# A change to a kernel

A Trainium2 kernel in raw Bass for eight cores. Each change is traced through the code before it is run; then its result is given, and at the end why.

## The inputs

From the reference program:

~~~python
kernel_name = 'mk_seq_preln_d1_jaxref_1024_645bd3'
def setup_inputs(seed: int = 0):
    np.random.seed(seed)
    _w = jnp.asarray
    def _L0_attn_setup():
        import jax, jax.numpy as jnp
        import numpy as np
        B, N, C, H = (4, 8192, 1024, 16)
        D = C // H
        key = jax.random.key(seed)
        k1, k2, k3 = jax.random.split(key, 3)
        scale_in = 1.0 / np.sqrt(C)
        return {'x': jax.random.normal(k1, (B, N, C), dtype=jnp.float32), 'w_qkv': jax.random.normal(k2, (C, 3 * C), dtype=jnp.float32) * scale_in, 'b_qkv': jnp.zeros((3 * C,), dtype=jnp.float32), 'w_proj': jax.random.normal(k3, (C, C), dtype=jnp.float32) * scale_in, 'b_proj': jnp.zeros((C,), dtype=jnp.float32)}
    _L0_attn_in = _L0_attn_setup()
    def _L0_ffn_setup():
        import jax, jax.numpy as jnp
        import numpy as np
        B, T, D, E, FF, K = (4, 1024, 1024, 8, 2048, 2)
        SINKHORN_ITERS = 3
        def _sinkhorn(log_alpha, iters=SINKHORN_ITERS):
            for _ in range(iters):
                log_alpha = log_alpha - jax.nn.logsumexp(log_alpha, axis=-1, keepdims=True)
                log_alpha = log_alpha - jax.nn.logsumexp(log_alpha, axis=-2, keepdims=True)
            gates = jnp.exp(log_alpha)
            return gates / (jnp.sum(gates, axis=-1, keepdims=True) + 1e-08)
        key = jax.random.key(seed)
        ks = jax.random.split(key, 7)
        scale = 0.02
        return {'x': jax.random.normal(ks[0], (B, T, D), dtype=jnp.float32), 'router_w': jax.random.normal(ks[1], (E, D), dtype=jnp.float32) * scale, 'router_b': jnp.zeros((E,), dtype=jnp.float32), 'temperature': jnp.ones((1,), dtype=jnp.float32) * 0.5, 'wg': jax.random.normal(ks[2], (E, D, FF), dtype=jnp.float32) * scale, 'wp': jax.random.normal(ks[3], (E, D, FF), dtype=jnp.float32) * scale, 'wo': jax.random.normal(ks[4], (E, FF, D), dtype=jnp.float32) * scale}
    _L0_ffn_in = _L0_ffn_setup()
    _d = {
        "L0_attn_x": _L0_attn_in["x"],
        "L0_attn_w_qkv": _L0_attn_in["w_qkv"],
        "L0_attn_b_qkv": _L0_attn_in["b_qkv"],
        "L0_attn_w_proj": _L0_attn_in["w_proj"],
        "L0_attn_b_proj": _L0_attn_in["b_proj"],
        "L0_ffn_router_w": _L0_ffn_in["router_w"],
        "L0_ffn_router_b": _L0_ffn_in["router_b"],
        "L0_ffn_temperature": _L0_ffn_in["temperature"],
        "L0_ffn_wg": _L0_ffn_in["wg"],
        "L0_ffn_wp": _L0_ffn_in["wp"],
        "L0_ffn_wo": _L0_ffn_in["wo"],
    }
    _x0 = _d["L0_attn_x"]
    _d["L0_attn_x"] = jax.random.normal(jax.random.fold_in(jax.random.key(seed), 1), (8, 4096, 1024), dtype=_x0.dtype)
    del _x0
    return _d
~~~

## The kernel

This version passes the check below. Parts that the changes do not touch are left out, as marked.

~~~python
import numpy as np
import ml_dtypes
from contextlib import ExitStack
import concourse.bass as bass
import concourse.mybir as mybir
from concourse.bass_utils import run_bass_kernel_spmd
F32 = mybir.dt.float32
BF16 = mybir.dt.bfloat16
U32 = mybir.dt.uint32
I32 = mybir.dt.int32
AF = mybir.ActivationFunctionType
ALU = mybir.AluOpType
AX = mybir.AxisListType
NTOK = 4096
DM = 1024
E = 8
FF = 2048
NSUB = NTOK // 128
EPS_LN = 1e-5
KVW = 65
NX = 71
N0 = 36
LEAD = 4
NP = 6
PIECE = 8192
SKIP = 1.0e6
SCRATCH = 4096
TOP = 229344
W1 = TOP - 2 * NP * PIECE
W0 = W1 - 2 * NP * PIECE
LO = 4224
WRK = W0 - 24576
A0 = TOP - 65536
R0 = TOP - 2 * 2 * PIECE
ORDER = sorted([(max(j, 2 * j - LEAD + 1), 0, j) for j in range(N0)]
               + [(min(LEAD + 2 * j, N0 + j), 1, j) for j in range(NX - N0)])
assert [o[0] for o in ORDER] == list(range(NX))
ORDER = [(st, j) for _, st, j in ORDER]
def column(x):
    st, j = ORDER[x]
    return N0 * st + j
def follower(x):
    st, j = ORDER[x]
    return j + 1 < (N0, NX - N0)[st]
# ... lines 45 to 66 left out
def build_program():
    nc = bass.Bass("TRN2", target_bir_lowering=False, dynamic_dma_scratch_size=SCRATCH)
    assert nc.sbuf_top == TOP, nc.sbuf_top
    x_d = nc.dram_tensor("x", [NTOK, DM], F32, kind="ExternalInput").ap()
    wqkv_d = nc.dram_tensor("w_qkv", [DM, 3 * DM], F32, kind="ExternalInput").ap()
    bqkv_d = nc.dram_tensor("b_qkv", [3 * DM], F32, kind="ExternalInput").ap()
    wproj_d = nc.dram_tensor("w_proj", [DM, DM], F32, kind="ExternalInput").ap()
    bproj_d = nc.dram_tensor("b_proj", [DM], F32, kind="ExternalInput").ap()
    rw_d = nc.dram_tensor("router_w", [E, DM], F32, kind="ExternalInput").ap()
    rb_d = nc.dram_tensor("router_b", [E], F32, kind="ExternalInput").ap()
    temp_d = nc.dram_tensor("temperature", [1], F32, kind="ExternalInput").ap()
    wall_d = [nc.dram_tensor(f"w_experts{q}", [E * 128, PIECE], F32, kind="ExternalInput").ap() for q in range(NP)]
    identb_d = nc.dram_tensor("identb", [128, 128], BF16, kind="ExternalInput").ap()
    cf_d = nc.dram_tensor("c_f32", [128, 184], F32, kind="ExternalInput").ap()
    cb_d = nc.dram_tensor("c_chunk", [128, 64], BF16, kind="ExternalInput").ap()
    cn_d = nc.dram_tensor("c_count", [128, 128], BF16, kind="ExternalInput").ap()
    cu_d = nc.dram_tensor("c_upper", [128, 128], BF16, kind="ExternalInput").ap()
    cl_d = nc.dram_tensor("c_totals", [128, 528], BF16, kind="ExternalInput").ap()
    out_d = nc.dram_tensor("out", [NTOK + 128, DM], F32, kind="ExternalOutput").ap()
    h2_d = nc.dram_tensor("h2_rows", [NTOK, DM], BF16, kind="Internal").ap()
    gate_d = nc.dram_tensor("gates", [NTOK * E, 1], F32, kind="Internal").ap()
    x_t = x_d.rearrange("(s p) d -> s p d", p=128)
    h2_t = h2_d.rearrange("(s p) d -> s p d", p=128)
    out_t = out_d.rearrange("(s p) d -> s p d", p=128)
    wall_t = [w.rearrange("(n p) c -> n p c", p=128) for w in wall_d]
    es = ExitStack()
    def man(name, shape, dt, off):
        return nc.alloc_sbuf_tensor_at(name, shape, dt, offset=off)
    class Region:
        def __init__(self, base, end):
            self.at, self.end = base, end
        def __call__(self, name, shape, dt=F32):
            size = (shape[1] * (4 if dt in (F32, U32, I32) else 2) + 31) // 32 * 32
            assert self.at + size <= self.end, (name, self.at + size - self.end)
            self.at += size
            return man(name, shape, dt, self.at - size)
    assert nc.sbuf_base <= LO
    keep = Region(LO, WRK)
    identb = keep("identb_s", [128, 128], BF16)
    kvbd = man("kvbd", [128, 8 * 2 * KVW], BF16, keep.at)
    idxW = keep("idxW", [128, NX], U32)
    idxT = keep("idxT", [128, NX], U32)
    idxS = keep("idxS", [128, NX], U32)
    idxG = keep("idxG", [128, NX], U32)
    gt = keep("gt", [128, NX])
    low = Region(WRK, WRK + 8192)
    cf = low("cf", [128, 184])
    cb = low("cb", [128, 64], BF16)
    cnum = low("cnum", [128, 128], BF16)
    cu = low("cu", [128, 128], BF16)
    cl = low("cl", [128, 528], BF16)
    rwT = low("rwT", [128, 8 * E], BF16)
    tmp1 = low("tmp1", [1, 4])
    rtA = low("rtA", [128, 2])
    rtemp = low("rtemp", [128, 1])
    rb_row = low("rb_row", [1, E], BF16)
    onesrow = low("onesrow", [1, 128], BF16)
    onesb = low("onesb", [128, 1], BF16)
    onesf = low("onesf", [128, 128])
    onescol = low("onescol", [128, 1])
    epsc = low("epsc", [128, 1])
    negone = low("negone", [128, 1])
    bq = low("bq", [128, 8])
    scores = low("scores", [128, 256])
    z16b = low("z16b", [128, 16])
    z16c = low("z16c", [128, 16])
    mv12 = [low(f"mv12{i}", [128, 12]) for i in range(2)]
    mv2 = [low(f"mv2{i}", [128, 2]) for i in range(2)]
    nmean = [low(f"nmean{i}", [128, 1]) for i in range(2)]
    lnv = low("lnv", [128, 1])
    rstd = low("rstd", [128, 1])
    nmr = low("nmr", [128, 1])
    rstd1 = low("rstd1", [128, 1])
    sk8 = low("sk8", [128, 8])
    sk8L = low("sk8L", [128, 8])
    mid = Region(WRK + 8192, WRK + 24576)
    acH = [mid(f"acH{i}", [128, DM], BF16) for i in range(2)]
    h2T = mid("h2T", [128, DM], BF16)
    ac_bf = mid("ac_bf", [128, DM], BF16)
    aT_bf = mid("aT_bf", [128, DM], BF16)
    bprojB = mid("bprojB", [128, DM])
    rws = mid("rws", [E, DM], BF16)
    ph1 = Region(W0, W0 + 8 * PIECE)
    wkv_sb = ph1("wkv_sb", [128, 8 * 2048], BF16)
    xt_sb = [ph1(f"xt{i}", [128, DM]) for i in range(2)]
    h1b = [ph1(f"h1b{i}", [128, DM], BF16) for i in range(2)]
    kb_bf = [ph1(f"kb{i}", [128, DM], BF16) for i in range(2)]
    vb_bf = [ph1(f"vb{i}", [128, 16 * KVW], BF16) for i in range(2)]
    kx = ph1("kx", [128, DM])
    ke = ph1("ke", [128, DM])
    ph2a = Region(W0, W0 + 4 * PIECE)
    q_sb = [ph2a(f"q{i}", [128, 8 * 512], BF16) for i in range(2)]
    qr = [ph2a(f"qr{i}", [128, 512]) for i in range(2)]
    qe = [ph2a(f"qe{i}", [128, 512]) for i in range(2)]
    ph2b = Region(W0 + 8 * PIECE, W1)
    wq_sb = ph2b("wq_sb", [128, 8 * DM], BF16)
    xt2_sb = [ph2b(f"xt2_{i}", [128, DM]) for i in range(4)]
    ph2 = Region(W1, A0)
    wproj_sb = ph2("wproj_sb", [128, 8 * DM], BF16)
    ph1b = Region(ph2.at, A0)
    bk1 = ph1b("bk1", [128, DM])
    bv = ph1b("bv", [128, DM])
    x1_sb = [ph2(f"x1_{i}", [128, DM]) for i in range(2)]
    base_sb = [ph2(f"base{i}", [128, DM]) for i in range(2)]
    h1T = man("h1T", [128, 8 * NTOK], BF16, A0)
    rou = Region(A0, TOP)
    cn = rou("cn", [128, 128 * 64], BF16)
    onehL = rou("onehL", [128, 128 * 64], BF16)
    onehX = rou("onehX", [128, 2 * NX * 64], BF16)
    exC = rou("exC", [128, NX * 7])
    exU, exE, exB, exP, tkR, tkF, tkM = (rou(n, [128, NX]) for n in ("exU", "exE", "exB", "exP", "tkR", "tkF", "tkM"))
    tab = rou("tab", [128, 2 * NX])
    wsel, skE, sk2, sel1, sel2, vslot = (rou(n, [128, 256]) for n in ("wsel", "skE", "sk2", "sel1", "sel2", "vslot"))
    skr = Region(WRK + 8192 + 4096, WRK + 24576)
    tslot, ntc = (skr(n, [128, 256]) for n in ("tslot", "ntc"))
    selb = skr("selb", [128, 256], BF16)
    totB = [skr(f"totB{i}", [128, 128], BF16) for i in range(2)]
    sk32, sk32b, sk32c, sk32d, sk32l = (skr(n, [128, 32]) for n in ("sk32", "sk32b", "sk32c", "sk32d", "sk32l"))
    tri = skr("tri", [128, 64])
    cnt, ntile, tend, tst = (low(n, [128, 8]) for n in ("cnt", "ntile", "tend", "tst"))
    tnc = low("tnc", [128, 4])
    slot = low("slot", [128, 64])
    sloti = low("sloti", [128, 64], I32)
    slotu = low("slotu", [128, 64], I32)
    uF, mF, wF = (low(n, [128, 64]) for n in ("uF", "mF", "wF"))
    loB = low("loB", [128, 64], BF16)
    xB = low("xB", [128, 64], BF16)
    wts = [man("wts0", [128, NP * PIECE], BF16, W0), man("wts1", [128, NP * PIECE], BF16, W1)]
    wrk = Region(WRK, W0)
    ysb = [wrk(f"ysb{i}", [128, DM]) for i in range(2)]
    rt = wrk("rt", [128, 512])
    th = [keep(f"th{i}", [128, 512], BF16) if i == 2 else wrk(f"th{i}", [128, 512], BF16) for i in range(3)]
    hgT = [wrk(f"hgT{i}", [128, DM], BF16) for i in range(2)]
    tT = wrk("tT", [128, FF], BF16)
    hg = [wrk(f"hg{i}", [128, DM], BF16) for i in range(2)]
    esp = ExitStack()
    def ps(name, shape, dt=F32):
        return esp.enter_context(nc.psum_tensor(name, shape, dt))
    p1kv = [ps(f"p1kv{i}", [128, 512]) for i in range(3)]
    p1tr = ps("p1tr", [128, DM], BF16)
    p1kvx = [ps(f"p1kvx{i}", [128, 4 * KVW]) for i in range(2)]
    p1q = ps("p1q", [128, 512])
    p2sc = ps("p2sc", [128, 256])
    esp.close()
    p2at = [ps(f"p2at{i}", [128, 6 * KVW]) for i in range(3)]
    p2tt = ps("p2tt", [128, DM], BF16)
    p2pr = [ps(f"p2pr{i}", [128, 512]) for i in range(2)]
    esp.close()
    psk = ps("psk", [128, 8])
    psTot = ps("psTot", [128, 2])
    psR = ps("psR", [128, 264])
    psTab = ps("psTab", [128, 2 * NX])
    esp.close()
    p3g = [ps(f"p3g{i}", [128, 512]) for i in range(2)]
    p3p = [ps(f"p3p{i}", [128, 512]) for i in range(2)]
    p3t = ps("p3t", [128, 512], BF16)
    p3h = ps("p3h", [128, DM], BF16)
    p3o = [ps(f"p3o{i}", [128, 512]) for i in range(2)]
    esp.close()
    def sem(name):
        return es.enter_context(nc.semaphore("s_" + name))
    s_init, s_wk, s_wv, s_wq, s_wproj, s_rw, s_brow, s_bk, s_bv, s_bq, s_bp, s_con = (
        sem(n) for n in ("init", "wk", "wv", "wq", "wproj", "rw", "brow", "bk", "bv", "bq", "bp", "con"))
    s_x = [sem("x0"), sem("x1")]
    s_xr = [sem(f"xr{i}") for i in range(4)]
    s_w = [[sem(f"w{b}{q}") for q in range(NP)] for b in range(2)]
    s_wi = [[sem(f"wi{b}{q}") for q in range(NP)] for b in range(2)]
    s_hg = [sem("hg0"), sem("hg1")]
    s_gt = [sem("gt0"), sem("gt1")]
    s_bst = [sem("bst0"), sem("bst1")]
    s_hst = [sem("hst0"), sem("hst1")]
    s_gst, s_add = sem("gst"), sem("add")
    s_cst, s_rwt, s_rwc = sem("cst"), sem("rwt"), sem("rwc")
    s_ln, s_h1, s_tp, s_tpf = (sem(n) for n in ("ln", "h1", "tp", "tpf"))
    s_kv, s_kvf, s_ke, s_kb, s_acc = (sem(n) for n in ("kv", "kvf", "ke", "kb", "acc"))
    s_q, s_qa, s_qf, s_kvb = (sem(n) for n in ("q", "qa", "qf", "kvb"))
    s_at, s_atf, s_ta, s_taf, s_pr, s_xb, s_x1v = (sem(n) for n in ("at", "atf", "ta", "taf", "pr", "xb", "x1v"))
    s_l2, s_h2, s_bs, s_th, s_thf, s_sc = (sem(n) for n in ("l2", "h2", "bs", "th", "thf", "sc"))
    s_skv, s_sks, s_skt, s_cn = (sem(n) for n in ("skv", "sks", "skt", "cn"))
    s_rkv, s_rkt, s_one, s_idx = (sem(n) for n in ("rkv", "rkt", "one", "idx"))
    s_hp, s_hT, s_gp, s_rl, s_tm, s_tp3, s_tT, s_o, s_y = (
        sem(n) for n in ("hp", "hT", "gp", "rl", "tm", "tp3", "tT", "o", "y"))
    s_vv, s_ss = sem("vv"), sem("ss")
    block = es.enter_context(nc.Block())
    @block.sync
    def _(sy):
        sy.dma_start(out=xt_sb[0][:], in_=x_t[0]).then_inc(s_x[0], 16)
        sy.dma_start(out=identb[:], in_=identb_d).then_inc(s_init, 16)
        sy.dma_start(out=tmp1[0:1, 0:1], in_=temp_d.unsqueeze(0)).then_inc(s_init, 16)
        sy.dma_start(out=xt_sb[1][:], in_=x_t[1]).then_inc(s_x[1], 16)
        sy.dma_start(out=cf[:], in_=cf_d).then_inc(s_con, 16)
        sy.dma_start(out=cb[:], in_=cb_d).then_inc(s_con, 16)
        sy.dma_start(out=cnum[:], in_=cn_d).then_inc(s_con, 16)
        sy.dma_start(out=cu[:], in_=cu_d).then_inc(s_con, 16)
        sy.dma_start(out=cl[:], in_=cl_d).then_inc(s_con, 16)
        for i in range(2, NSUB):
            sy.wait_ge(s_h1, i - 1)
            sy.dma_start(out=xt_sb[i % 2][:], in_=x_t[i]).then_inc(s_x[i % 2], 16)
        def load_x(i):
            if i >= 4:
                sy.wait_ge(s_x1v, 2 * (i - 3))
            sy.dma_start(out=xt2_sb[i % 4][:], in_=x_t[i]).then_inc(s_xr[i % 4], 16)
        for i in range(4):
            load_x(i)
        for i in range(NSUB):
            sy.wait_ge(s_h2, i + 1)
            sy.dma_start(out=h2_t[i], in_=acH[i % 2][:]).then_inc(s_hst[i % 2], 16)
            sy.wait_ge(s_bs, i + 1)
            sy.dma_start(out=out_t[i], in_=base_sb[i % 2][:]).then_inc(s_bst[i % 2], 16)
            if i + 4 < NSUB:
                load_x(i + 4)
        sy.wait_ge(s_rkv, 4)
        sy.dma_start(out=gate_d.rearrange("(i p e) o -> p i (e o)", p=128, e=E),
                     in_=wsel[:].rearrange("p (i e) -> p i e", e=E)).then_inc(s_gst, 16)
        sy.wait_ge(s_add, 16 * NX)
    @block.gpsimd
    def _(gp):
        wkv3 = wkv_sb[:].rearrange("p (k c) -> p k c", c=2048)
        wqkv_3 = wqkv_d.rearrange("(k p) c -> p k c", p=128)
        gp.dma_start(out=rws[:], in_=rw_d).then_inc(s_rw, 16)
        gp.dma_start(out=wkv3[:, :, 0:DM], in_=wqkv_3[:, :, DM:2 * DM]).then_inc(s_wk, 16)
        gp.dma_start(out=wkv3[:, :, DM:2 * DM], in_=wqkv_3[:, :, 2 * DM:3 * DM]).then_inc(s_wv, 16)
        gp.dma_start(out=wq_sb[:].rearrange("p (k c) -> p k c", c=DM), in_=wqkv_3[:, :, 0:DM]).then_inc(s_wq, 16)
        gp.dma_start(out=rb_row[:], in_=rb_d.unsqueeze(0)).then_inc(s_brow, 16)
        gp.dma_start(out=wproj_sb[:].rearrange("p (k c) -> p k c", c=DM),
                     in_=wproj_d.rearrange("(k p) c -> p k c", p=128)).then_inc(s_wproj, 16)
        def first_piece(q):
            gp.dma_start(out=wts[0][:, PIECE * q:PIECE * (q + 1)], in_=wall_t[q][0]).then_inc(s_wi[0][q], 16)
        def first_quarter(n):
            q, h = divmod(n, 4)
            gp.dma_start(out=wts[1][:, PIECE * q + 2048 * h:PIECE * q + 2048 * (h + 1)],
                         in_=wall_t[q][E - 1][:, 2048 * h:2048 * (h + 1)]).then_inc(s_wi[1][q], 16)
        gp.wait_ge(s_bp, 16)
        gp.wait_ge(s_acc, NSUB)
        early = [2, 3]
        for i in range(NSUB):
            gp.wait_ge(s_xr[i % 4], 16 * (i // 4 + 1))
            gp.tensor_tensor(xt2_sb[i % 4][:], xt2_sb[i % 4][:], bprojB[:], ALU.add).then_inc(s_xb, 1)
            if i >= 20 and i % 4 == 0 and early:
                first_piece(early.pop(0))
        last_piece_row = gp.to_reg(E * 128 - 1)
        last_out_row = gp.to_reg(NTOK + 127)
        def gather_tokens(x):
            if x >= 2:
                gp.wait_ge(s_hp, x - 1)
            gp.indirect_dma_start(out=hg[x % 2][:], out_offset=None, in_=h2_d,
                                  in_offset=bass.IndirectOffsetOnAxis(ap=idxT[:, column(x):column(x) + 1], axis=0)
                                  ).then_inc(s_hg[x % 2], 16)
        def gather_gates(x):
            if x >= 2:
                gp.wait_ge(s_gt[x % 2], 16 * (x // 2))
            c = column(x)
            gp.indirect_dma_start(out=gt[:, c:c + 1], out_offset=None, in_=gate_d,
                                  in_offset=bass.IndirectOffsetOnAxis(ap=idxG[:, c:c + 1], axis=0)
                                  ).then_inc(s_gt[x % 2], 16)
        def gather_weights(x, q):
            st, _ = ORDER[x]
            c = column(x) + 1
            gp.indirect_dma_start(out=wts[st][:, PIECE * q:PIECE * (q + 1)], out_offset=None, in_=wall_d[q],
                                  in_offset=bass.IndirectOffsetOnAxis(ap=idxW[:, c:c + 1], axis=0),
                                  bounds_check=last_piece_row, oob_is_err=False).then_inc(s_w[st][q], 16)
        def add_rows(x):
            gp.wait_ge(s_y, 2 * (x + 1))
            if x >= 1:
                gp.wait_ge(s_add, 16 * x)
            gp.indirect_dma_start(out=out_d,
                                  out_offset=bass.IndirectOffsetOnAxis(ap=idxS[:, column(x):column(x) + 1], axis=0),
                                  in_=ysb[x % 2][:], in_offset=None, bounds_check=last_out_row, oob_is_err=True,
                                  compute_op=ALU.add).then_inc(s_add, 16)
        gp.wait_ge(s_at, 3 * NSUB)
        gp.wait_ge(s_x1v, 2 * NSUB)
# ... lines 338 to 346 left out
        gp.wait_ge(s_idx, 2)
        gp.wait_ge(s_gst, 16)
        gather_gates(0)
        gather_tokens(2)
# ... lines 351 to 360 left out
                add_rows(x - 1)
                if follower(x - 1):
                    gp.wait_ge(s_o, 2 * x)
                    for q in range(4, NP):
                        gather_weights(x - 1, q)
            if x + 3 < NX:
                gather_tokens(x + 3)
            if follower(x):
                gp.wait_ge(s_gp, 4 * x + 4)
                gather_weights(x, 3)
            if x < LEAD:
                for n in range(3, 6):
                    first_quarter(6 * x + n)
        add_rows(NX - 1)
    @block.tensor
    def _(t):
        t.wait_ge(s_init, 32)
        t.wait_ge(s_cst, 1)
        t.matmul(p1q[:, 0:1], onesf[0:1, :], tmp1[0:1, 0:1], start=True, stop=True).then_inc(s_rwt, 1)
        t.wait_ge(s_rw, 16)
        for k in range(8):
            mm = t.transpose(p1tr[:, 8 * k:8 * (k + 1)], rws[:, 128 * k:128 * (k + 1)], identb[0:8, 0:8])
        mm.then_inc(s_rwt, 1)
        t.wait_ge(s_rwc, 2)
        def transpose_h1(i):
            t.wait_ge(s_h1, i + 1)
            if i >= 1:
                t.wait_ge(s_tpf, i)
            for j in range(8):
                mm = t.transpose(p1tr[:, 128 * j:128 * (j + 1)], h1b[i % 2][:, 128 * j:128 * (j + 1)], identb[:])
            mm.then_inc(s_tp, 1)
        def keys_and_values(i):
            t.wait_ge(s_tpf, i + 1)
            for cc in range(4):
                n = 4 * i + cc
                if i == 0 and cc == 0:
                    t.wait_ge(s_wk, 16)
                if i == 0 and cc == 2:
                    t.wait_ge(s_wv, 16)
                if n >= 3:
                    t.wait_ge(s_kvf, n - 2)
                for k in range(8):
                    mm = t.matmul(p1kv[n % 3][:], h1T[:, NTOK * k + 128 * i:NTOK * k + 128 * (i + 1)],
                                  wkv_sb[:, 2048 * k + 512 * cc:2048 * k + 512 * (cc + 1)],
                                  start=(k == 0), stop=(k == 7))
                mm.then_inc(s_kv, 1)
        def accumulate(i):
            t.wait_ge(s_kb, i + 1)
            t.wait_ge(s_kvf, 4 * (i + 1))
            for h in range(16):
                pair, half = divmod(h, 2)
                g, jj = divmod(pair, 4)
                mm = t.matmul(p1kvx[g][64 * half:64 * (half + 1), KVW * jj:KVW * (jj + 1)],
                              kb_bf[i % 2][:, 64 * h:64 * (h + 1)], vb_bf[i % 2][:, KVW * h:KVW * (h + 1)],
                              start=False, stop=False, skip_group_check=True)
            mm.then_inc(s_acc, 1)
        def query(n):
            sup, qc = divmod(n, 8)
            if n == 0:
                t.wait_ge(s_wq, 16)
            else:
                t.wait_ge(s_qa, n)
            for k in range(8):
                mm = t.matmul(p1q[:], wq_sb[:, DM * k + 128 * qc:DM * k + 128 * (qc + 1)],
                              h1T[:, NTOK * k + 512 * sup:NTOK * k + 512 * (sup + 1)], start=(k == 0), stop=(k == 7))
            mm.then_inc(s_q, 1)
        transpose_h1(0)
        for i in range(NSUB):
            if i + 1 < NSUB:
                transpose_h1(i + 1)
            keys_and_values(i)
            if i >= 1:
                accumulate(i - 1)
            if i == NSUB - 1:
                accumulate(i)
        for n in range(10):
            query(n)
        t.wait_ge(s_kvb, 1)
        t.wait_ge(s_wproj, 16)
        t.wait_ge(s_brow, 16)
        def attention(i):
            t.wait_ge(s_qf, 8 * (i // 4 + 1))
            for b in range(3):
                if i >= 1:
                    t.wait_ge(s_atf, 3 * (i - 1) + b + 1)
                for pair in range(3 * b, min(3 * b + 3, 8)):
                    u = pair - 3 * b
                    mm = t.matmul(p2at[b][:, 2 * KVW * u:2 * KVW * (u + 1)],
                                  q_sb[i // 4 % 2][:, 512 * pair + 128 * (i % 4):512 * pair + 128 * (i % 4 + 1)],
                                  kvbd[:, 2 * KVW * pair:2 * KVW * (pair + 1)], start=True, stop=True)
                mm.then_inc(s_at, 1)
        def transpose_attention(i):
            t.wait_ge(s_atf, 3 * (i + 1))
            if i >= 1:
                t.wait_ge(s_taf, i)
            if i >= 3:
                t.wait_ge(s_thf, i - 2)
            for j in range(8):
                mm = t.transpose(p2tt[:, 128 * j:128 * (j + 1)], ac_bf[:, 128 * j:128 * (j + 1)], identb[:])
            mm.then_inc(s_ta, 1)
        def project(i):
            t.wait_ge(s_taf, i + 1)
            for dmh in range(2):
                if i >= 1:
                    t.wait_ge(s_x1v, 2 * (i - 1) + dmh + 1)
                for k in range(8):
                    mm = t.matmul(p2pr[dmh][:], aT_bf[:, 128 * k:128 * (k + 1)],
                                  wproj_sb[:, DM * k + 512 * dmh:DM * k + 512 * (dmh + 1)],
                                  start=(k == 0), stop=(k == 7))
                mm.then_inc(s_pr, 1)
        def transpose_h2(i):
            t.wait_ge(s_h2, i + 1)
            t.wait_ge(s_taf, min(i + 3, NSUB))
            if i >= 1:
                t.wait_ge(s_thf, i)
            for j in range(8):
                mm = t.transpose(p2tt[:, 128 * j:128 * (j + 1)], acH[i % 2][:, 128 * j:128 * (j + 1)], identb[:])
            mm.then_inc(s_th, 1)
        def score(i):
            t.wait_ge(s_thf, i + 1)
            for k in range(8):
                t.matmul(p2sc[:, 8 * i:8 * (i + 1)], h2T[:, 128 * k:128 * (k + 1)],
                         rwT[:, 8 * k:8 * (k + 1)], start=(k == 0), stop=False)
            t.matmul(p2sc[:, 8 * i:8 * (i + 1)], onesrow[0:1, 0:128], rb_row[:],
                     start=False, stop=True).then_inc(s_sc, 1)
# ... lines 486 to 519 left out
        def transpose_tokens(x):
            t.wait_ge(s_hg[x % 2], 16 * (x // 2 + 1))
            if x >= 1:
                t.wait_ge(s_hT, x)
            for j in range(8):
                mm = t.transpose(p3h[:, 128 * j:128 * (j + 1)], hg[x % 2][:, 128 * j:128 * (j + 1)], identb[:])
            mm.then_inc(s_hp, 1)
        def have_piece(x, q):
            st, j = ORDER[x]
            if j == 0:
                t.wait_ge(s_wi[st][q], (16, 64)[st])
            else:
                t.wait_ge(s_w[st][q], 16 * j)
# ... lines 533 to 547 left out
        def transpose_t(n):
            t.wait_ge(s_tm, n + 1)
            if n >= 1:
                t.wait_ge(s_tT, n)
            for j in range(4):
                mm = t.transpose(p3t[:, 128 * j:128 * (j + 1)], th[n % 3][:, 128 * j:128 * (j + 1)], identb[:])
            mm.then_inc(s_tp3, 1)
# ... lines 555 to 584 left out
    def _(v):
        done = [0]
        def own(op):
            done[0] += 1
            op.then_inc(s_vv, 1)
            v.wait_ge(s_vv, done[0])
        v.memset(onesrow[:], 1.0)
        v.memset(onesb[:], 1.0)
        v.memset(onesf[:], 1.0)
        v.memset(onescol[:], 1.0)
        v.memset(epsc[:], EPS_LN)
        v.memset(negone[:], -1.0)
        v.memset(p1kvx[0][:], 0.0)
        v.memset(p1kvx[1][:], 0.0)
        v.memset(kvbd[:], 0.0)
        v.memset(vb_bf[0][:], 1.0)
        own(v.memset(vb_bf[1][:], 1.0))
        v.wait_ge(s_init, 32)
        v.engine_nop().then_inc(s_cst, 1)
        def statistics(i, src, parts, done_sem):
            pr = i % 2
            for hf in range(2):
                v.wait_ge(*parts[hf])
                last = v.bn_stats(mv12[pr][:, 6 * hf:6 * (hf + 1)], src[:, 512 * hf:512 * (hf + 1)])
            own(last)
            own(v.bn_aggr(mv2[pr][:], mv12[pr][:]))
            v.tensor_scalar(nmean[pr][:], mv2[pr][:, 0:1], -1.0, None, ALU.mult).then_inc(done_sem, 1)
        def statistics_x(i):
            if i >= 2:
                v.wait_ge(s_h1, i - 1)
            loaded = (s_x[i % 2], 16 * (i // 2 + 1))
            statistics(i, xt_sb[i % 2], (loaded, loaded), s_ln)
        def evacuate_h1(i):
            v.wait_ge(s_tp, i + 1)
            v.tensor_copy(h1T[:].rearrange("p (j t) -> p j t", t=NTOK)[:, :, 128 * i:128 * (i + 1)],
                          p1tr[:].rearrange("p (j t) -> p j t", t=128)).then_inc(s_tpf, 1)
        def key_plus_one(i, cc):
            v.wait_ge(s_kv, 4 * i + cc + 1)
            if i >= 1 and cc == 0:
                v.wait_ge(s_kb, i)
            v.tensor_tensor(kx[:, 512 * cc:512 * (cc + 1)], p1kv[(4 * i + cc) % 3][:],
                            bk1[:, 512 * cc:512 * (cc + 1)], ALU.add).then_inc(s_kvf, 1)
        def value(i, cc):
            v.wait_ge(s_kv, 4 * i + 2 + cc + 1)
            if i == 0 and cc == 0:
                v.wait_ge(s_bv, 16)
            if i >= 2 and cc == 0:
                v.wait_ge(s_acc, i - 1)
            v.tensor_tensor(vb_bf[i % 2][:, 8 * KVW * cc:8 * KVW * (cc + 1)].rearrange("p (h c) -> p h c", c=KVW)[:, :, 0:64],
                            p1kv[(4 * i + 2 + cc) % 3][:].rearrange("p (h c) -> p h c", c=64),
                            bv[:, 512 * cc:512 * (cc + 1)].rearrange("p (h c) -> p h c", c=64),
                            ALU.add).then_inc(s_kvf, 1)
        def key(i):
            v.wait_ge(s_ke, i + 1)
            if i >= 2:
                v.wait_ge(s_acc, i - 1)
            v.scalar_tensor_tensor(kb_bf[i % 2][:], kx[:], 1.0, ke[:], ALU.max, ALU.min).then_inc(s_kb, 1)
        def query(n):
            sup, qc = divmod(n, 8)
            v.wait_ge(s_qa, n + 1)
            if sup >= 2:
                v.wait_ge(s_at, 12 * (sup - 1))
            v.scalar_tensor_tensor(q_sb[sup % 2][:, 512 * qc:512 * (qc + 1)],
                                   qr[n % 2][:], 1.0, qe[n % 2][:], ALU.add, ALU.min).then_inc(s_qf, 1)
        statistics_x(0)
        statistics_x(1)
        v.wait_ge(s_rwt, 1)
        own(v.tensor_copy(rtA[:, 0:1], p1q[:, 0:1]))
        own(v.tensor_scalar(rtA[:, 1:2], rtA[:, 0:1], 0.1, None, ALU.max))
        v.reciprocal(rtemp[:], rtA[:, 1:2]).then_inc(s_rwc, 1)
        v.wait_ge(s_rwt, 2)
        v.tensor_copy(rwT[:], p1tr[:, 0:64]).then_inc(s_rwc, 1)
        evacuate_h1(0)
        v.wait_ge(s_bk, 16)
        own(v.tensor_scalar(bk1[:], bk1[:], 1.0, None, ALU.add))
        for i in range(NSUB):
            if i + 1 < NSUB:
                evacuate_h1(i + 1)
            if i + 2 < NSUB:
                statistics_x(i + 2)
            key_plus_one(i, 0)
            key_plus_one(i, 1)
            value(i, 0)
            key(i)
            value(i, 1)
            if i == NSUB - 1:
                v.wait_ge(s_acc, NSUB)
                kv3 = kvbd[:].rearrange("p (j c) -> p j c", c=2 * KVW)
                for g in range(2):
                    src = p1kvx[g][:].rearrange("p (j c) -> p j c", c=KVW)
                    v.tensor_copy(kv3[0:64, 4 * g:4 * (g + 1), 0:KVW], src[0:64])
                    last = v.tensor_copy(kv3[64:128, 4 * g:4 * (g + 1), KVW:2 * KVW], src[64:128])
                last.then_inc(s_kvb, 1)
        for n in range(10):
            query(n)
        def attention(i):
            v.wait_ge(s_at, 3 * (i + 1))
            heads = [p2at[b][:, 0:KVW * (6 if b < 2 else 4)].rearrange("p (h c) -> p h c", c=KVW) for b in range(3)]
            for b in range(3):
                nh = 6 if b < 2 else 4
                last = v.tensor_scalar(z16b[:, 6 * b:6 * b + nh].unsqueeze(2), heads[b][:, :, 64:65], 1e-8, None, ALU.add)
            own(last)
            own(v.reciprocal(z16c[:], z16b[:]))
            if i >= 1:
                v.wait_ge(s_ta, i)
            for b in range(3):
                nh = 6 if b < 2 else 4
                v.tensor_tensor(ac_bf[:, 384 * b:384 * b + 64 * nh].rearrange("p (h c) -> p h c", c=64),
                                heads[b][:, :, 0:64],
                                z16c[:, 6 * b:6 * b + nh].unsqueeze(2).broadcast_to([128, nh, 64]),
                                ALU.mult).then_inc(s_atf, 1)
        def project(i):
            v.wait_ge(s_xb, i + 1)
            if i >= 2:
                v.wait_ge(s_bs, i - 1)
            for dmh in range(2):
                v.wait_ge(s_pr, 2 * i + dmh + 1)
                v.tensor_tensor(x1_sb[i % 2][:, 512 * dmh:512 * (dmh + 1)], p2pr[dmh][:],
                                xt2_sb[i % 4][:, 512 * dmh:512 * (dmh + 1)], ALU.add).then_inc(s_x1v, 1)
            statistics(i, x1_sb[i % 2], ((s_x1v, 2 * i + 1), (s_x1v, 2 * i + 2)), s_l2)
        attention(0)
        for i in range(NSUB):
            if 2 * i + 10 < 64:
                query(2 * i + 10)
            if i + 1 < NSUB:
# ... lines 710 to 713 left out
        def r3(buf):
            return buf[:].rearrange("p (s e) -> p s e", e=8)
        def over_e(small):
            return small[:].unsqueeze(2).broadcast_to([128, 32, 8])
# ... lines 718 to 737 left out
        own(v.reduce_sum(sk32[:], r3(skE), axis=AX.X))
        own(v.tensor_scalar(sk32b[:], sk32[:], 1e-8, None, ALU.add))
        own(v.reciprocal(sk32c[:], sk32b[:]))
        own(v.tensor_tensor(r3(sk2), r3(skE), over_e(sk32c), ALU.mult))
        first = cf[:, 2:10].unsqueeze(1).broadcast_to([128, 32, 8])
        def pick(gates, best, sel):
            own(v.reduce_max(best[:], r3(gates), axis=AX.X))
            own(v.tensor_tensor(r3(sel), r3(gates), over_e(best), ALU.is_ge))
            own(v.tensor_tensor(r3(tslot), r3(sel), first, ALU.mult))
            own(v.reduce_max(sk32d[:], r3(tslot), axis=AX.X))
            own(v.tensor_tensor(r3(sel), r3(tslot), over_e(sk32d), ALU.is_equal))
        pick(sk2, sk32, sel1)
        own(v.scalar_tensor_tensor(skE[:], sel1[:], -1e30, sk2[:], ALU.mult, ALU.add))
        pick(skE, sk32b, sel2)
        v.tensor_tensor(selb[:], sel1[:], sel2[:], ALU.add).then_inc(s_rkv, 1)
        own(v.tensor_tensor(sk32c[:], sk32[:], sk32b[:], ALU.add))
        own(v.tensor_scalar(sk32[:], sk32c[:], 1e-8, None, ALU.add))
        own(v.reciprocal(sk32d[:], sk32[:]))
        v.wait_ge(s_rkt, 1)
# ... lines 757 to 765 left out
        own(v.reduce_sum(tst[:], ntc[:].rearrange("p (e m) -> p e m", m=32), axis=AX.X))
        own(v.tensor_scalar(ntile[:], tst[:], 1.0, None, ALU.max))
        own(v.tensor_tensor(tri[:].rearrange("p (a e) -> p a e", e=8), cf[:, 42:106].rearrange("p (a e) -> p a e", e=8),
                            ntile[:].unsqueeze(1).broadcast_to([128, 8, 8]), ALU.mult))
        own(v.reduce_sum(tend[:], tri[:].rearrange("p (a e) -> p a e", e=8), axis=AX.X))
        own(v.tensor_tensor(cnt[:], tend[:], ntile[:], ALU.subtract))
        own(v.tensor_scalar(tst[:], cnt[:], 128.0, None, ALU.mult))
        v.tensor_scalar(tnc[:, 1:2], tend[:, 7:8], float(N0 - 1), None, ALU.add)
        own(v.tensor_scalar(tnc[:, 0:1], tend[:, 7:8], float(N0 - NX), None, ALU.add))
        own(v.tensor_scalar(tnc[:, 2:3], tend[:, 3:4], tnc[:, 0:1], float(N0), ALU.max, ALU.min))
        v.tensor_scalar(tnc[:, 3:4], tnc[:, 2:3], -1.0, None, ALU.add)
        own(v.tensor_tensor(r3(vslot), psR[:, 0:256].rearrange("p (s e) -> p s e", e=8),
                            tst[:].unsqueeze(1).broadcast_to([128, 32, 8]), ALU.add))
        own(v.tensor_tensor(tslot[:], sel1[:], vslot[:], ALU.mult))
        v.reduce_sum(slot[:, 0:32], r3(tslot), axis=AX.X)
# ... lines 781 to 787 left out
        v.tensor_scalar(mF[:], uF[:], tnc[:, 2:3], None, ALU.is_ge)
        own(v.tensor_scalar(wF[:], uF[:], -2.0, tnc[:, 1:2], ALU.mult, ALU.add))
        own(v.tensor_tensor(slot[:], wF[:], mF[:], ALU.mult))
        own(v.tensor_tensor(xB[:], uF[:], slot[:], ALU.add))
        v.wait_ge(s_cn, 1)
        cn3 = cn[:].rearrange("p (w c) -> p w c", c=64)
# ... lines 794 to 797 left out
        v.tensor_tensor(onehL[:].rearrange("p (w c) -> p w c", c=64), cn3, loB[:].unsqueeze(1).broadcast_to([128, 128, 64]),
                        ALU.is_equal).then_inc(s_one, 1)
        v.tensor_scalar(exU[:, 0:N0], cf[:, 106:142], tnc[:, 3:4], None, ALU.min)
        own(v.tensor_scalar(exU[:, N0:NX], cf[:, 142:177], tend[:, 7:8], tnc[:, 2:3], ALU.add, ALU.max))
        own(v.tensor_tensor(exC[:].rearrange("p (x e) -> p x e", e=7), exU[:].unsqueeze(2).broadcast_to([128, NX, 7]),
                            tend[:, 0:7].unsqueeze(1).broadcast_to([128, NX, 7]), ALU.is_ge))
        own(v.reduce_sum(exE[:], exC[:].rearrange("p (x e) -> p x e", e=7), axis=AX.X))
        v.tensor_scalar(exB[:], exE[:], 128.0, cf[:, 0:1], ALU.mult, ALU.add)
        own(v.tensor_tensor(exP[:, 1:NX], exE[:, 1:NX], exE[:, 0:NX - 1], ALU.is_equal))
        v.scalar_tensor_tensor(idxW[:, 1:NX], exP[:, 1:NX], SKIP, exB[:, 1:NX], ALU.mult, ALU.add)
        v.wait_ge(s_rkt, 3)
        own(v.tensor_copy(tab[:], psTab[:]))
        own(v.scalar_tensor_tensor(tkR[:], tab[:, 0:NX], 128.0, tab[:, NX:2 * NX], ALU.mult, ALU.add))
        v.tensor_scalar(idxT[:], tkR[:], -128.0, 0.0, ALU.add, ALU.max).then_inc(s_idx, 1)
        v.tensor_scalar(tkF[:], tkR[:], -128.0, 0.0, ALU.add, ALU.max)
        own(v.tensor_scalar(tkM[:], tab[:, 0:NX], 0.0, cf[:, 1:2], ALU.is_equal, ALU.mult))
        v.scalar_tensor_tensor(idxS[:], tkR[:], -128.0, tkM[:], ALU.add, ALU.add)
        v.scalar_tensor_tensor(idxG[:], tkF[:], 8.0, exE[:], ALU.mult, ALU.add).then_inc(s_idx, 1)
        v.wait_ge(s_idx, 2)
        def product(n):
            v.wait_ge(s_rl, n + 1)
            if n >= 3:
                v.wait_ge(s_tp3, n - 2)
            v.tensor_tensor(th[n % 3][:], rt[:], p3p[n % 2][:], ALU.mult).then_inc(s_tm, 1)
        def tokens(x):
            v.wait_ge(s_hp, x + 1)
            if x >= 2:
                v.wait_ge(s_gp, 4 * (x - 1))
            v.tensor_copy(hgT[x % 2][:], p3h[:]).then_inc(s_hT, 1)
        def rows(x):
            v.wait_ge(s_gt[x % 2], 16 * (x // 2 + 1))
            if x >= 2:
                v.wait_ge(s_add, 16 * (x - 1))
            for dmh in range(2):
                v.wait_ge(s_o, 2 * x + dmh + 1)
                v.tensor_scalar(ysb[x % 2][:, 512 * dmh:512 * (dmh + 1)], p3o[dmh][:], gt[:, column(x):column(x) + 1],
                                None, ALU.mult).then_inc(s_y, 1)
        tokens(0)
        for x in range(NX):
            for c in range(3):
                product(4 * x + c)
            if x >= 1:
                rows(x - 1)
            if x + 1 < NX:
                tokens(x + 1)
            product(4 * x + 3)
        rows(NX - 1)
    @block.scalar
    def _(s):
        done = [0]
        def own(op):
            done[0] += 1
            op.then_inc(s_ss, 1)
            s.wait_ge(s_ss, done[0])
        def scale_of_rows(i):
            own(s.activation(lnv[:], mv2[i % 2][:, 1:2], AF.Ln, bias=epsc[:, 0:1]))
            own(s.activation(rstd[:], lnv[:], AF.Exp, scale=-0.5))
            return s.activation(nmr[:], nmean[i % 2][:], AF.Identity, scale=rstd[:, 0:1])
        def normalize_x(i):
            s.wait_ge(s_ln, i + 1)
            own(scale_of_rows(i))
            if i >= 2:
                s.wait_ge(s_tp, i - 1)
            s.activation(h1b[i % 2][:], xt_sb[i % 2][:], AF.Identity, bias=nmr[:, 0:1],
                         scale=rstd[:, 0:1]).then_inc(s_h1, 1)
        def exp_key(i):
            s.wait_ge(s_kvf, 4 * i + 2)
            if i >= 1:
                s.wait_ge(s_kb, i)
            s.activation(ke[:], kx[:], AF.Exp, bias=negone[:, 0:1]).then_inc(s_ke, 1)
        def query(n):
            s.wait_ge(s_q, n + 1)
            if n >= 2:
                s.wait_ge(s_qf, n - 1)
            qc = n % 8
            if n == 0:
                s.wait_ge(s_bq, 16)
            s.activation(qr[n % 2][:], p1q[:], AF.Relu, bias=bq[:, qc:qc + 1])
            s.activation(qe[n % 2][:], p1q[:], AF.Exp, bias=bq[:, qc:qc + 1]).then_inc(s_qa, 1)
        s.dma_start(out=bk1[:], in_=bqkv_d[DM:2 * DM].unsqueeze(0).broadcast_to([128, DM])).then_inc(s_bk, 16)
        s.dma_start(out=bv[:], in_=bqkv_d[2 * DM:3 * DM].unsqueeze(0).broadcast_to([128, DM])).then_inc(s_bv, 16)
        normalize_x(0)
        normalize_x(1)
        s.dma_start(out=bq[:], in_=bqkv_d[0:DM].rearrange("(c p) -> p c", p=128),
                    allow_slow_non_contiguous=True).then_inc(s_bq, 16)
        s.dma_start(out=bprojB[:], in_=bproj_d.unsqueeze(0).broadcast_to([128, DM])).then_inc(s_bp, 16)
        for i in range(NSUB):
            if i + 2 < NSUB:
                normalize_x(i + 2)
            exp_key(i)
        for n in range(10):
            query(n)
        def evacuate_attention(i):
            s.wait_ge(s_ta, i + 1)
            if i >= 1:
                s.wait_ge(s_pr, 2 * i)
            s.copy(aT_bf[:], p2tt[:]).then_inc(s_taf, 1)
        def evacuate_h2(i):
            s.wait_ge(s_th, i + 1)
            if i >= 1:
                s.wait_ge(s_sc, i)
            s.copy(h2T[:], p2tt[:]).then_inc(s_thf, 1)
        def normalize_x1(i):
            pr = i % 2
            s.wait_ge(s_l2, i + 1)
            scale_of_rows(i)
            own(s.activation(rstd1[:], rstd[:], AF.Identity, bias=onescol[:, 0:1]))
            if i >= 2:
                s.wait_ge(s_th, i - 1)
                s.wait_ge(s_hst[pr], 16 * (i // 2))
            s.activation(acH[pr][:], x1_sb[pr][:], AF.Identity, bias=nmr[:, 0:1], scale=rstd[:, 0:1]).then_inc(s_h2, 1)
            if i >= 2:
                s.wait_ge(s_bst[pr], 16 * (i // 2))
            s.activation(base_sb[pr][:], x1_sb[pr][:], AF.Identity, bias=nmr[:, 0:1],
                         scale=rstd1[:, 0:1]).then_inc(s_bs, 1)
        for i in range(NSUB + 2):
            if i < NSUB:
                evacuate_attention(i)
            if 2 * i + 10 < 64:
                query(2 * i + 10)
            if i >= 2:
                evacuate_h2(i - 2)
            if 1 <= i <= NSUB:
                normalize_x1(i - 1)
            if 2 * i + 11 < 64:
                query(2 * i + 11)
        for it in range(3):
            s.wait_ge(s_skv, 4 * it + 1)
            s.activation(sk2[:], skE[:], AF.Exp).then_inc(s_sks, 1)
            s.wait_ge(s_skv, 4 * it + 2)
            s.activation(sk32l[:], sk32b[:], AF.Ln).then_inc(s_sks, 1)
            s.wait_ge(s_skt, it + 1)
            s.activation(sk8L[:], psk[:], AF.Ln).then_inc(s_sks, 1)
        s.wait_ge(s_skv, 12)
        s.activation(skE[:], scores[:], AF.Exp).then_inc(s_sks, 1)
        s.wait_ge(s_at, 3 * NSUB)
        s.wait_ge(s_con, 80)
        s.copy(cn[:].rearrange("p (w c) -> p w c", c=64),
               cnum[:].unsqueeze(2).broadcast_to([128, 128, 64])).then_inc(s_cn, 1)
        def relu(n):
            s.wait_ge(s_gp, n + 1)
            if n >= 1:
                s.wait_ge(s_tm, n)
            s.activation(rt[:], p3g[n % 2][:], AF.Relu).then_inc(s_rl, 1)
        def evacuate_t(n):
            x, c = divmod(n, 4)
            s.wait_ge(s_tp3, n + 1)
            if c == 0 and x >= 1:
                s.wait_ge(s_o, 2 * x)
            s.copy(tT[:, 512 * c:512 * (c + 1)], p3t[:]).then_inc(s_tT, 1)
# ... lines 948 to 956 left out
def expert_rows(wg, wp, wo):
    g = wg.reshape(E, 8, 128, 4, 512).transpose(3, 0, 2, 1, 4).reshape(4, E * 128, 4096)
    p = wp.reshape(E, 8, 128, 4, 512).transpose(3, 0, 2, 1, 4).reshape(4, E * 128, 4096)
    o = wo.reshape(E, 2, 8, 128, DM).transpose(1, 0, 3, 2, 4).reshape(2, E * 128, PIECE)
    gp = np.ascontiguousarray(np.concatenate([g, p], axis=2))
    return [gp[0], gp[1], gp[2], gp[3], np.ascontiguousarray(o[0]), np.ascontiguousarray(o[1])]
_NC_CACHE = None
def kernel(L0_attn_x, L0_attn_w_qkv, L0_attn_b_qkv, L0_attn_w_proj, L0_attn_b_proj,
# ... lines 965 to 984 left out
    if _NC_CACHE is None:
        _NC_CACHE = build_program()
# ... lines 987 to 991 left out
~~~

## The check

Each version is built for the chip and then run in the instruction-level simulator with its race detector on. The run must end, and the outputs must be finite and agree with the reference within bounds. A version can fail by a data race, a semaphore race, a deadlock, NaN or inf, wrong values, a read of memory that it has not written, or a refusal by the build. The simulator fills memory that was never written with NaN and refuses most reads of bytes that still belong to an earlier tile.

## Change 1, to the kernel above

~~~diff
--- before.py
+++ after.py
@@ -127,6 +127,7 @@
     epsc = low("epsc", [128, 1])
     negone = low("negone", [128, 1])
     bq = low("bq", [128, 8])
+    bq1 = low("bq1", [128, 8])
     scores = low("scores", [128, 256])
     z16b = low("z16b", [128, 16])
     z16c = low("z16c", [128, 16])
@@ -235,7 +236,7 @@
     s_gt = [sem("gt0"), sem("gt1")]
     s_bst = [sem("bst0"), sem("bst1")]
     s_hst = [sem("hst0"), sem("hst1")]
-    s_gst, s_add = sem("gst"), sem("add")
+    s_gst, s_add, s_qp = sem("gst"), sem("add"), sem("qp")
     s_cst, s_rwt, s_rwc = sem("cst"), sem("rwt"), sem("rwc")
     s_ln, s_h1, s_tp, s_tpf = (sem(n) for n in ("ln", "h1", "tp", "tpf"))
     s_kv, s_kvf, s_ke, s_kb, s_acc = (sem(n) for n in ("kv", "kvf", "ke", "kb", "acc"))
@@ -419,7 +420,7 @@
             if n == 0:
                 t.wait_ge(s_wq, 16)
             else:
-                t.wait_ge(s_qa, n)
+                t.wait_ge(s_qp, n)
             for k in range(8):
                 mm = t.matmul(p1q[:], wq_sb[:, DM * k + 128 * qc:DM * k + 128 * (qc + 1)],
                               h1T[:, NTOK * k + 512 * sup:NTOK * k + 512 * (sup + 1)], start=(k == 0), stop=(k == 7))
@@ -645,7 +646,7 @@
             if sup >= 2:
                 v.wait_ge(s_at, 12 * (sup - 1))
             v.scalar_tensor_tensor(q_sb[sup % 2][:, 512 * qc:512 * (qc + 1)],
-                                   qr[n % 2][:], 1.0, qe[n % 2][:], ALU.add, ALU.min).then_inc(s_qf, 1)
+                                   qr[n % 2][:], 1.0, qe[n % 2][:], ALU.max, ALU.min).then_inc(s_qf, 1)
         statistics_x(0)
         statistics_x(1)
         v.wait_ge(s_rwt, 1)
@@ -872,8 +873,10 @@
             qc = n % 8
             if n == 0:
                 s.wait_ge(s_bq, 16)
-            s.activation(qr[n % 2][:], p1q[:], AF.Relu, bias=bq[:, qc:qc + 1])
-            s.activation(qe[n % 2][:], p1q[:], AF.Exp, bias=bq[:, qc:qc + 1]).then_inc(s_qa, 1)
+                own(s.activation(bq1[:], bq[:], AF.Identity, bias=onescol[:, 0:1]))
+            s.activation(qr[n % 2][:], p1q[:], AF.Identity, bias=bq1[:, qc:qc + 1]).then_inc(s_qp, 1)
+            s.wait_ge(s_qp, n + 1)
+            s.activation(qe[n % 2][:], qr[n % 2][:], AF.Exp, bias=negone[:, 0:1]).then_inc(s_qa, 1)
         s.dma_start(out=bk1[:], in_=bqkv_d[DM:2 * DM].unsqueeze(0).broadcast_to([128, DM])).then_inc(s_bk, 16)
         s.dma_start(out=bv[:], in_=bqkv_d[2 * DM:3 * DM].unsqueeze(0).broadcast_to([128, DM])).then_inc(s_bv, 16)
         normalize_x(0)
~~~

### Trace

1. Inventory of the diff.
 - `bq1 = low("bq1", [128, 8])`: new fp32 buffer of 32 bytes in `low`. It moves `scores` and every later `low` buffer up 32 bytes.
 - `s_qp`: one new semaphore.
 - PE `query(n)`: the guard on `p1q` becomes `t.wait_ge(s_qp, n)`; it was `s_qa`.
 - Vector `query(n)`: op0 becomes `ALU.max`; it was `ALU.add`.
 - Scalar `query(n)`: at n = 0 it computes `bq1` from `bq` and `onescol`. `qr` is now Identity with bias `bq1`, incrementing `s_qp`. After a wait on `s_qp`, `qe` is Exp of `qr` with bias `negone`, incrementing `s_qa`.

2. Does `low` still fit 8192 bytes? Sizes are rounded to 32.
 - `cf` 736, `cb` 128, `cnum` 256, `cu` 256, `cl` 1056, `rwT` 128 reach 2560.
 - `tmp1`, `rtA`, `rtemp`, `rb_row` reach 2688; `onesrow` 2944; `onesb` 2976; `onesf` 3488; `onescol`, `epsc`, `negone` 3584; `bq` 3616; `bq1` 3648.
 - `scores` 4672, `z16b` and `z16c` 4800, `mv12` 4928, `mv2` 4992, `nmean` 5056. The six 32-byte buffers from `lnv` to `sk8L` reach 5248.
 - `cnt` to `tst` 5376, `tnc` 5408, `slot`, `sloti`, `slotu` 6176, `uF`, `mF`, `wF` 6944, `loB` and `xB` 7200.
 The total is 7200 of 8192, so the assert in `Region` holds.

3. Does the shift give a buffer a new neighbour in time? `low` spans WRK to WRK+8192. In the last phase `wrk` puts `ysb0` at 0 to 4096 and `ysb1` at 4096 to 8192, exactly over `low`. `skr` starts at WRK+12288 and `mid` at WRK+8192, so neither touches it. `scores` already straddled the boundary at 4096 (3616 to 4640) and still does (3648 to 4672). The first `ysb` write is vector `rows(0)`, after `s_o` reaches 1. That needs expert work, which depends on `s_idx`, hence on the routing, on all of attention, and on `s_qf` 64. `bq1` is last read by scalar query 63, whose `s_qa` precedes `s_qf` 64. No reader survives to that point.

4. Who writes `bq1` before its first read? At n = 0 scalar does `s.wait_ge(s_bq, 16)`, so the `bq` DMA has landed at the full count. Then `own(s.activation(bq1[:], bq[:], AF.Identity, bias=onescol[:, 0:1]))` increments `s_ss` and waits for that value before the next activation reads `bq1`. The `own` counter and the emitted waits advance together in program order, so the extra call keeps the `s_ss` numbering consistent.

5. Are `onescol` and `negone` written and ordered before scalar reads them? Vector memsets both, then executes `own(v.memset(vb_bf[1][:], 1.0))`, which waits for the last memset. The Trainium skill describes the VectorE queue as strict FIFO, with the next op not starting until the pipeline empties when it is held. The chain to scalar runs through `s_ln`, incremented after that wait and taken in `normalize_x(0)`, long before query 0. The buffers have no other printed writer in this phase, so the new reads at query 0 have a producer behind them.

6. Is the arithmetic the same? Old: min(relu(z)+1, exp(z)), with z = p1q + bq. New: `qr` = z+1, `qe` = exp(z+1−1), output min(max(z+1, 1), exp).
 - z = 2: min(3, 7.39) = 3 in both.
 - z = −1: min(1, 0.368) = 0.368 in both.
 - z = 0: 1 in both.
 Adding and removing 1 in fp32 costs about 1e-7 absolute in z, below the bf16 rounding of `q_sb`. For column qc, `bq1[:, qc:qc + 1]` holds bq+1 of the same column, a [128,1] fp32 pointer operand. The vector operands remain fp32 SBUF tiles with an immediate 1.0 and two ALU ops.

7. Does `s_qp` release `p1q` too early? PE query n overwrites `p1q` after `s_qp` reaches n, i.e. the Identity of query n−1 has completed, since the increment is attached to that activation. Is there a second reader? Exp now takes `qr[n % 2][:]`, so `p1q` has exactly one scalar reader per trip.
 - n = 0: PE waits `s_wq`. The earlier vector read of `p1q[:, 0:1]` is behind `t.wait_ge(s_rwc, 2)`.
 - n = 1: PE waits `s_qp` ≥ 1 and may write while Exp of query 0 reads `qr[0]` in SBUF.
 - n = 63: PE waits `s_qp` ≥ 63.
 The Trainium skill's bank collision rule is met: no PE write and scalar read of that bank overlap.

8. Is `qr` safe between Identity and Exp, and against reuse? Exp reads what the preceding scalar instruction wrote, and the skill warns that same-engine read-after-write needs a semaphore. `s.wait_ge(s_qp, n + 1)` stands between them: n = 0 waits 1, n = 20 waits 21, n = 63 waits 64. Only that activation increments `s_qp`, once per query, so no other increment can satisfy the wait.
 Reuse at n = 2: `s.wait_ge(s_qf, n - 1)` waits 1, so vector query 0 has read `qr[0]` and `qe[0]`. Vector query 0 itself waited `s_qa` ≥ 1, incremented by the Exp that read `qr[0]`. Thus both readers of slot 0 finish before the rewrite. At n = 63, `s_qf` ≥ 62 covers query 61 in slot 1.

9. Does vector still see `qr` complete with only `s_qa`? Scalar issues Exp after its wait on `s_qp` n+1, and Exp's completion raises `s_qa` to n+1. So the `qr` write precedes vector's read through both semaphores.

10. Can the weaker PE guard expose the aliased region? `q_sb`, `qr` and `qe` lie over `wkv_sb`. Scalar's first write there, `qr[0]`, waits `s_q` ≥ 1, incremented by PE after `keys_and_values(31)`; matmuls complete in program order per the skill. `wq_sb` and `h1T` are only read by PE queries. Attention still waits `s_qf`, unchanged in count. Pieces 2 and 3, loaded early, begin at W0+32768, past `ph2a`.

11. Could it hang? Scalar query n waits `s_q` n+1; PE query n waits `s_qp` n, produced by scalar query n−1. That count arrives no later than the old `s_qa` n, with no new dependency on vector or PE. Scalar's own wait is on an activation already issued. Part of the PE phase-two schedule is left out, but any `s_qa` count used there is still produced once per query. The printed semaphores number about 100, below the 256 on the core, of which some are reserved.

12. Weighing. No fault was found in space, producers, PSUM sharing, slot reuse, arithmetic or waits. The riskiest new access is PE's earlier overwrite of `p1q`; it is closed by Exp reading `qr` instead and by `.then_inc(s_qp, 1)` on the sole `p1q` reader. The next is Exp's read of `qr`, closed by `s.wait_ge(s_qp, n + 1)`. The forecast is that this version passes.

Verdict before the run: it passes the check (chance of passing: 96 in 100).

### Result

The version passed the check.

## Why change 1 passed

A near version failed with a data race:

~~~text
RaceCondition: Single-core race (core 0)
READ(bq1_67) without proper synchronization with prior op WRITE(bq1_67) which is Activation instruction #165, but this READ is only synchronized with Activation instructions through #164.
Prior Instruction I-20886 : ACT Activation out=[dt.float32@bq1_67_set:[[8, 128], [1, 8]]] in=[dt.float32@bq_66_set:[[8, 128], [1, 8]], dt.float32@onescol_63_set:[[1, 128], [1, 1]], 1, 0] func=ActivationFunctionType.Identity 
[cut]
~~~

From that version to this one:

~~~diff
--- before.py
+++ after.py
@@ -874,6 +874,7 @@
             if n == 0:
                 s.wait_ge(s_bq, 16)
-                s.activation(bq1[:], bq[:], AF.Identity, bias=onescol[:, 0:1])
+                own(s.activation(bq1[:], bq[:], AF.Identity, bias=onescol[:, 0:1]))
             s.activation(qr[n % 2][:], p1q[:], AF.Identity, bias=bq1[:, qc:qc + 1]).then_inc(s_qp, 1)
+            s.wait_ge(s_qp, n + 1)
             s.activation(qe[n % 2][:], qr[n % 2][:], AF.Exp, bias=negone[:, 0:1]).then_inc(s_qa, 1)
         s.dma_start(out=bk1[:], in_=bqkv_d[DM:2 * DM].unsqueeze(0).broadcast_to([128, DM])).then_inc(s_bk, 16)
~~~

The easiest place to break was the chain of scalar activations in `query(n)`, where two values are now produced and consumed on the same engine. `bq1` is written by an Identity and read as a pointer bias by the next activation; `qr[n % 2]` is written by that one and read by the Exp after it. Program order on the scalar queue is not enough.

The near version left the `bq1` write bare. Its message names exactly that pair: the write of `bq1_67`, "Activation instruction #165", with the reader "only synchronized with Activation instructions through #164". In this version `own(s.activation(bq1[:], bq[:], AF.Identity, bias=onescol[:, 0:1]))` increments `s_ss` and waits for it before the reader.

The near version also lacked `s.wait_ge(s_qp, n + 1)` before the Exp. The message does not reach that pair; likely it would have been reported next (not run). Here the wait covers it.

The deciding rule comes from the message: a ScalarE read of what ScalarE wrote needs a wait or an explicit drain that shows the producer completed. The Vector page's warning about same-engine read-after-write, which includes a ScalarE accumulator output used as the next op's `scale`, points the same way.

PE's earlier release is sound because `s_qp` is incremented by the only scalar reader of `p1q`.

On a chip. No chip run of this version is shown, and a pass in the simulator leaves that open.

The trace in hindsight. The forecast was right. Steps 4 and 8 decided it: they place a wait between each new scalar write and its scalar reader, at `own(...)` for `bq1` and at `s.wait_ge(s_qp, n + 1)` for `qr`. Step 7's claim of one `p1q` reader per trip holds in the printed lines.

Step 2's total of 7200 bytes recounts correctly. In step 3, "`scores` already straddled the boundary at 4096 (3616 to 4640)" is right in numbers and the shifted 3648 to 4672 follows, so nothing there fails. 

Steps 10 and 11 lean on a PE phase partly left out. The pass settles their doubts for the simulator: no deadlock and no race over `p1q` or the buffers over `wkv_sb`.

To carry over. When a change makes one ScalarE activation read what the previous one wrote, as data or as a pointer bias, check that a semaphore wait on the producer's completion or an explicit drain stands between them. When a PSUM release moves to an earlier increment, check that its instruction is the last reader of that bank.
